# A change to a kernel

A Trainium2 kernel in Tile. Each change is traced through the code before it is run; then its result is given, and at the end why.

## The inputs

The reference program's inputs, by name, type and shape:

~~~text
x: float32 [2, 1024, 256]
ctx_1024: float32 [2, 64, 256]
mask_BxSxS2_bk1: bool [2, 1024, 64]
L0_attn_w_q: float32 [16, 256, 64]
L0_attn_w_k: float32 [16, 256, 64]
L0_attn_w_v: float32 [16, 256, 64]
L0_attn_w_o: float32 [1024, 256]
L0_xattn_W_kv: float32 [256, 512]
L0_xattn_b_kv: float32 [512]
L0_xattn_W_q: float32 [256, 256]
L0_xattn_b_q: float32 [256]
L0_xattn_W1: float32 [256, 1024]
L0_xattn_b1: float32 [1024]
L0_xattn_W2: float32 [1024, 256]
L0_xattn_b2: float32 [256]
L0_ffn_Wr: float32 [256, 8]
L0_ffn_br: float32 [8]
L0_ffn_W1: float32 [8, 256, 1024]
L0_ffn_b1: float32 [8, 1024]
L0_ffn_W2: float32 [8, 1024, 256]
L0_ffn_b2: float32 [8, 256]
L1_attn_W_qkv: float32 [256, 768]
L1_attn_b_qkv: float32 [768]
L1_attn_W_proj: float32 [256, 256]
L1_attn_b_proj: float32 [256]
L1_xattn_wq: float32 [256, 256]
L1_xattn_wk: float32 [256, 256]
L1_xattn_wv: float32 [256, 256]
L1_xattn_wo: float32 [256, 256]
L1_ffn_clip_x: float32 [1]
L1_ffn_clip_down: float32 [1]
L1_ffn_w_gate: float32 [704, 256]
L1_ffn_w_up: float32 [704, 256]
L1_ffn_w_down: float32 [256, 704]
~~~

## The kernel

This version passes the check below. Parts that the changes do not touch are left out, as marked.

~~~python
from contextlib import ExitStack
import concourse.bass as bass
import concourse.tile as tile
from concourse import mybir, bass_isa
from concourse.masks import make_identity
from concourse._compat import with_exitstack
F32 = mybir.dt.float32
BF16 = mybir.dt.bfloat16
U8 = mybir.dt.uint8
F32R = mybir.dt.float32r
I32 = mybir.dt.int32
AF = mybir.ActivationFunctionType
ALU = mybir.AluOpType
AX = mybir.AxisListType
P = 128
B, S, D = 2, 1024, 256
T = B * S
NG = 4
GT = T // NG
SK = 64
E = 8
EPS = 1e-5
QMAX = 127.0
MAGIC = 12582912.0
R_XK, R_XQ, R_XB1, R_MB1, R_LQ, R_LK = 0, 2, 4, 12, 76, 78
class Decoder:
    def __init__(self, ctx, tc, t):
        self.ctx, self.tc, self.nc, self.t = ctx, tc, tc.nc, t
        self.n_evac = 0
        pool = lambda name, bufs, **kw: ctx.enter_context(tc.tile_pool(name=name, bufs=bufs, **kw))
        self.const = pool("const", 1)
        self.wp = pool("weights", 5)
        self.xp = pool("x", 6)
        self.rp = pool("r", 4)
        self.sm = pool("small", 4)
        self.ps_s = pool("ps_s", 2, space=bass.MemoryType.PSUM)
        self.ps_t = pool("ps_t", 3, space=bass.MemoryType.PSUM)
        self.ps_a = pool("ps_a", 1, space=bass.MemoryType.PSUM)
    def wide(self):
        return self.ps_s.tile([P, 2, 512], F32, tag="s", name="wide")
    def bank(self):
        return self.ps_t.tile([P, 512], F32, tag="t", name="bank")
    def acc(self):
        return self.ps_a.tile([P, 512], F32, tag="a", name="acc")
    def evac(self, out, in_, scale=None, by=None):
        nc = self.nc
        if by is None:
            self.n_evac += 1
            by = nc.vector if self.n_evac % 2 else nc.scalar
        if by is nc.vector:
            if scale is None:
                nc.vector.tensor_copy(out, in_)
            else:
                nc.vector.tensor_scalar(out, in_, scale, None, ALU.mult)
        elif scale is None:
            nc.scalar.copy(out, in_)
        else:
            nc.scalar.activation(out, in_, AF.Copy, scale=scale)
    def weight(self, src, parts, cols):
        w = self.wp.tile([P, 2048], F32, tag="w", name="w")
        v = w[:, : parts * cols].rearrange("p (a c) -> p a c", a=parts)
        if src is not None:
            self.nc.sync.dma_start(v, src)
        return v
    def setup(self):
        nc, t, const = self.nc, self.t, self.const
        self.ident = const.tile([P, P], F32, name="ident")
        make_identity(nc, self.ident)
        self.identb = const.tile([P, P], BF16, name="identb")
        nc.vector.tensor_copy(self.identb, self.ident)
        self.nhalf = const.tile([P, 4], F32, name="nhalf")
        nc.gpsimd.memset(self.nhalf, -0.5)
        self.x = []
        for g in range(NG):
            xg = self.xp.tile([P, 4, D], F32, tag="x", name="xg")
# ... lines 76 to 80 left out
        rows = const.tile([P, P], F32, name="rows")
# ... lines 82 to 91 left out
        ps = self.bank()
        nc.tensor.transpose(ps[:, 0:P], rows, self.ident)
        self.cols = const.tile([P, P], F32, name="cols")
        nc.vector.tensor_copy(self.cols, ps[:, 0:P])
        def row(name, src, n):
            r = const.tile([P, n], F32, name=name)
            q.dma_start(r, src.partition_broadcast(P))
            return r
# ... lines 100 to 104 left out
        self.clip = const.tile([P, 2], F32, name="clip")
        q.dma_start(self.clip[:, 0:1], t["L1_ffn_clip_x"].partition_broadcast(P))
        q.dma_start(self.clip[:, 1:2], t["L1_ffn_clip_down"].partition_broadcast(P))
        self.mb2 = const.tile([E, D], F32, name="mb2")
        q.dma_start(self.mb2, t["L0_ffn_b2"])
        ctxn = const.tile([P, D], F32, name="ctxn")
        q.dma_start(ctxn, t["ctx_1024"].rearrange("b s d -> (b s) d"))
        ps = self.bank()
        for c in range(2):
            nc.tensor.transpose(ps[:, c * P : (c + 1) * P], ctxn[:, c * P : (c + 1) * P], self.ident)
        self.ctxT = const.tile([P, 2, P], F32, name="ctxT")
        nc.vector.tensor_copy(self.ctxT.rearrange("p a c -> p (a c)"), ps[:, 0 : 2 * P])
    def transposed(self, xg):
        nc = self.nc
        xT = self.xp.tile([P, 2, GT], F32, tag="xT", name="xT", bufs=5)
        for c in range(2):
            ps = self.bank()
            for i in range(4):
                nc.tensor.transpose(
                    ps[:, i * P : (i + 1) * P], xg[:, i, c * P : (c + 1) * P], self.ident
                )
            self.evac(xT[:, c, :], ps)
        return xT
    def layernorm(self, r, by=None):
        x = self.xp.tile([P, 4, D], F32, tag="x", name="xg")
        self.normalise(x, r, range(4), by)
        return x
    def normalise(self, x, r, tiles, by=None):
        nc = self.nc
        n = len(tiles)
        mv = self.sm.tile([P, 4, 2], F32, tag="mv", name="mv")
        for k, i in enumerate(tiles):
            st = self.sm.tile([P, 6], F32, tag="st", name="st")
            nc.vector.bn_stats(st, r[:, i, :])
            nc.vector.bn_aggr(mv[:, k, :], st)
        ve = self.sm.tile([P, 4], F32, tag="ve", name="ve")
        nc.vector.tensor_scalar(ve[:, 0:n], mv[:, 0:n, 1], EPS, None, ALU.add)
        rstd = self.sm.tile([P, 4], F32, tag="rstd", name="rstd")
        nc.gpsimd.tensor_tensor(rstd[:, 0:n], ve[:, 0:n], self.nhalf[:, 0:n], ALU.pow)
        if by is nc.scalar:
            off = self.sm.tile([P, 4], F32, tag="off", name="off")
# ... lines 146 to 157 left out
    def projected(self, aT, wo, nchunk, i0):
        ps = self.acc().rearrange("p (i d) -> p i d", i=2)
        for i in range(2):
            for c in range(nchunk):
                self.nc.tensor.matmul(
                    ps[:, i, :], lhsT=aT[:, c, (i0 + i) * P : (i0 + i + 1) * P], rhs=wo[:, c, :],
                    start=c == 0, stop=c == nchunk - 1,
                )
        return ps
    def l0_attn(self):
        nc, t = self.nc, self.t
        NP = 8
        xT = [self.transposed(x) for x in self.x]
        wo = self.weight(t["L0_attn_w_o"].rearrange("(g p) d -> p g d", p=P), NP, D)
        with ExitStack() as s:
            pool = lambda n, k: s.enter_context(self.tc.tile_pool(name=n, bufs=k))
            pwp, qkp, vp, pp, aop = pool("wqkv", 2), pool("qk", 4), pool("v", 2), pool("p", 5), pool("ao", 9)
            wqkv, qk, vals, aT = {}, {}, {}, {}
            def load(u):
                w = wqkv[u] = pwp.tile([P, 3, 2, P], F32, tag="wqkv", name="wqkv")
                for k, name in enumerate(("w_q", "w_k", "w_v")):
                    for c in range(2):
                        nc.sync.dma_start(
                            w[:, k, c, :].rearrange("p (h k) -> p h k", k=64),
                            t["L0_attn_" + name][
                                2 * (u % NP) : 2 * (u % NP) + 2, c * P : (c + 1) * P, :
                            ].rearrange("h p k -> p h k"),
                        )
            def project(u, k, blk):
                if blk == 0:
                    qk[u, k] = qkp.tile([P, S], F32, tag="qk", name="qk")
# ... lines 189 to 198 left out
            def values(u, half):
                if half == 0:
                    vals[u] = vp.tile([P, 8, P], F32, tag="v", name="v")
                ps = self.bank().rearrange("p (k c) -> p k c", c=P)
                for k in range(4):
                    for c in range(2):
                        nc.tensor.matmul(
                            ps[:, k, :], lhsT=xT[2 * (u // NP) + half][:, c, k * P : (k + 1) * P],
                            rhs=wqkv[u][:, 2, c, :], start=c == 0, stop=c == 1,
                        )
                self.evac(vals[u][:, 4 * half : 4 * half + 4, :], ps)
            prob = {}
            def scores(n):
# ... lines 212 to 222 left out
                for h in range(2):
                    prob[n, h] = (
                        sc[h], self.sm.tile([P, 1], F32, tag="nm", name="nm"),
                        self.sm.tile([P, 1], F32, tag="sum", name="sum"),
                        pp.tile([P, S], F32, tag="p", name="p"),
                    )
            def most(n, h):
                if n < steps:
                    sc, nm, _, _ = prob[n, h]
                    nc.vector.tensor_reduce(nm, sc, AX.XY, ALU.max, negate=True)
            def exponentials(n, h):
                if n < steps:
                    sc, nm, sum_, p = prob[n, h]
                    nc.scalar.activation(
                        p, sc.rearrange("p a c -> p (a c)"), AF.Exp, bias=nm, accum_out=sum_
                    )
            def normalised(n, h):
                if n < steps:
                    _, _, sum_, p = prob[n, h]
                    rs = self.sm.tile([P, 1], F32, tag="rs", name="rs")
                    nc.vector.reciprocal(rs, sum_)
                    nc.gpsimd.tensor_scalar(p, p, rs, 1.0, ALU.mult, ALU.mult)
            turned = {}
            def turn(n, h):
# ... lines 247 to 258 left out
                return out
            def copy(n, h, half, ps, by):
                self.evac(
                    turned[n // 2, h][:, half * 4 : half * 4 + 4, (n % 2) * P : (n % 2 + 1) * P],
                    ps[half].rearrange("p (k q) -> p k q", q=P), by=by,
                )
            def mix(m):
# ... lines 266 to 276 left out
                if qb == 0:
                    aT[u] = aop.tile([P, S], F32, tag="aoT", name="aoT")
                self.evac(aT[u][:, qb * 256 : (qb + 1) * 256], av[:, 0:256], by=nc.vector)
            res, nxT = {}, [None] * NG
            def output(g, i):
                if i == 0:
                    res[g] = self.rp.tile([P, 4, D], F32, tag="r", name="r")
# ... lines 284 to 295 left out
            def onward(g):
                nxT[g] = self.transposed(self.x[g])
            steps = B * NP * 8
            extra = {}
            def at(n, f, *args):
                extra.setdefault(n, []).append((f, args))
            for u in range(B * NP):
# ... lines 303 to 314 left out
            def others(n):
                for f, args in extra.pop(n, ()):
                    f(*args)
# ... lines 318 to 349 left out
    def l0_xattn(self):
# ... lines 351 to 355 left out
        wr = self.gp.tile([P, 2, E], F32, name="wr")
        nc.sync.dma_start(wr, t["L0_ffn_Wr"].rearrange("(c p) e -> p c e", p=P))
        with ExitStack() as s:
            one = s.enter_context(self.tc.tile_pool(name="xa1", bufs=1))
            two = s.enter_context(self.tc.tile_pool(name="xa2", bufs=2))
            kT = one.tile([P, 2, P], F32, name="xkT")
            v = one.tile([SK, B, D], F32, name="xv")
            qT, prob, pT, oT, hT, res, xT = {}, {}, {}, {}, {}, {}, {}
            def keys():
# ... lines 365 to 371 left out
                for m in range(2):
# ... lines 373 to 375 left out
                    )
            def values():
                ps = self.bank()
                for b in range(B):
                    for c in range(2):
                        nc.tensor.matmul(
                            ps[0:SK, b * D : (b + 1) * D], lhsT=self.ctxT[:, c, b * SK : (b + 1) * SK],
                            rhs=wkv[:, c, D : 2 * D], start=c == 0, stop=c == 1,
                        )
                nc.vector.tensor_tensor(
                    v, ps[0:SK, :].rearrange("p (b d) -> p b d", b=B),
                    self.xbv[0:SK, :].unsqueeze(1).to_broadcast([SK, B, D]), ALU.add,
                )
            def queries(g):
                if g >= NG:
                    return
                res[g] = self.rp.tile([P, 4, D], F32, tag="r", name="r")
# ... lines 393 to 395 left out
                qT[g] = two.tile([P, 2, GT], F32, tag="xqT", name="xqT")
# ... lines 397 to 406 left out
            def softmax(g):
# ... lines 408 to 418 left out
                nm = self.sm.tile([P, 4], F32, tag="nm4", name="nm4")
                nc.vector.tensor_reduce(nm, sc, AX.X, ALU.max, negate=True)
                p = prob[g] = two.tile(wide4, F32, tag="xp", name="xp")
                nc.vector.tensor_tensor(p, sc, nm.unsqueeze(2).to_broadcast(wide4), ALU.add)
                nc.scalar.activation(p, p, AF.Exp)
                sum_ = self.sm.tile([P, 4], F32, tag="sum4", name="sum4")
                nc.vector.tensor_reduce(sum_, p, AX.X, ALU.add)
                rs = self.sm.tile([P, 4], F32, tag="rs4", name="rs4")
                nc.vector.reciprocal(rs, sum_)
                nc.gpsimd.tensor_tensor(p, p, rs.unsqueeze(2).to_broadcast(wide4), ALU.mult)
            def turn(g):
                if g >= NG:
                    return
                ps = self.bank()
                for i in range(4):
                    nc.tensor.transpose(ps[0:SK, i * P : (i + 1) * P], prob[g][:, i, :], self.ident)
                pT[g] = two.tile([SK, GT], F32, tag="xpT", name="xpT")
                self.evac(pT[g], ps[0:SK, :])
            def mix(g):
                if g >= NG:
                    return
                oT[g] = two.tile([P, 2, GT], F32, tag="xoT", name="xoT")
                for m in range(2):
                    ps = self.bank()
                    nc.tensor.matmul(
                        ps, lhsT=v[:, g // 2, m * P : (m + 1) * P], rhs=pT[g], start=True, stop=True
                    )
                    self.evac(oT[g][:, m, :], ps)
            def up(g, f):
                if f == 0:
                    hT[g] = two.tile([P, 8, GT], F32, tag="xhT", name="xhT")
# ... lines 450 to 456 left out
                for k in range(2):
                    nc.scalar.activation(
                        hT[g][:, f + k, :], ps[:, k, :], AF.Gelu,
                        bias=self.cols[:, R_XB1 + f + k : R_XB1 + f + k + 1],
                    )
            def down(g, i):
                ps = self.bank()[:, 0:D]
                for f in range(8):
                    nc.tensor.matmul(
                        ps, lhsT=hT[g][:, f, i * P : (i + 1) * P], rhs=w2[:, f, :],
                        start=f == 0, stop=f == 7,
                    )
                nc.vector.tensor_tensor(res[g][:, i, :], ps, res[g][:, i, :], ALU.add)
                if i == 3:
                    self.x[g] = self.layernorm(res[g])
            def onward(g):
                if g >= 0:
                    xT[g] = self.transposed(self.x[g])
            def logits(g):
# ... lines 476 to 478 left out
                for n in range(4):
                    for c in range(2):
# ... lines 481 to 483 left out
                        )
                at = self.router[g // 2][:, 4 * (g % 2) : 4 * (g % 2) + 4, :]
                nc.vector.tensor_tensor(
                    at, ps, self.br.unsqueeze(1).to_broadcast([P, 4, E]), ALU.add
                )
                nc.vector.tensor_scalar(at, at, 0.5, None, ALU.mult)
            self.router = [self.gp.tile([P, 8, E], F32, name=f"router{b}") for b in range(B)]
            steps = iter(())
            def some():
                for _ in range(3):
                    next(steps, None)
            with self.tc.manual_schedule(engines={mybir.EngineType.PE}):
                with self.tc.high_priority(400):
                    keys()
                    queries(0)
                    values()
                    softmax(0)
                    turn(0)
# ... lines 502 to 531 left out
    def entmax(self, b):
        nc = self.nc
        NT = T // P // B
        full = [P, NT, E]
        xs = self.router[b]
        small = lambda name: self.gp.tile([P, NT], F32, tag=name, name=name)
        mx, lo, dm, tau, f_lo, sum_, pr = map(small, ("mx", "lo", "dm", "tau", "flo", "esum", "pr"))
        u = self.gp.tile(full, F32, tag="u", name="u")
        p = self.gates[b] = self.gp.tile(full, F32, name=f"gates{b}")
        def power(at):
            nc.vector.tensor_tensor(u, xs, at.unsqueeze(2).to_broadcast(full), ALU.subtract)
            nc.vector.scalar_tensor_tensor(p, u, 0.0, u, ALU.max, ALU.mult)
            nc.vector.tensor_reduce(sum_, p, AX.X, ALU.add)
        nc.vector.tensor_reduce(mx, xs, AX.X, ALU.max)
        nc.vector.tensor_scalar(lo, mx, -1.0, None, ALU.add)
        nc.vector.tensor_scalar(dm, mx, -((1.0 / E) ** 0.5), None, ALU.add)
        nc.vector.tensor_tensor(dm, dm, lo, ALU.subtract)
        power(lo)
        nc.vector.tensor_scalar(f_lo, sum_, -1.0, None, ALU.add)
        yield
        for _ in range(25):
            nc.vector.tensor_scalar(dm, dm, 0.5, None, ALU.mult)
            nc.vector.tensor_tensor(tau, lo, dm, ALU.add)
            power(tau)
            nc.vector.scalar_tensor_tensor(pr, sum_, -1.0, f_lo, ALU.add, ALU.mult)
            nc.vector.scalar_tensor_tensor(pr, pr, 0.0, dm, ALU.is_ge, ALU.mult)
            nc.vector.tensor_tensor(lo, lo, pr, ALU.add)
            yield
        nc.vector.reciprocal(sum_, sum_)
# ... lines 561 to 563 left out
    def l0_ffn(self):
        nc, t = self.nc, self.t
        with ExitStack() as s:
            one = s.enter_context(self.tc.tile_pool(name="moe1", bufs=1))
            two = s.enter_context(self.tc.tile_pool(name="moe2", bufs=3))
            ready = self.prepare(s.enter_context(self.tc.tile_pool(name="prep", bufs=1)))
            gT = one.tile([E, T], F32, name="gT")
            accs = {}
            def begin(b):
                for h in (2 * b, 2 * b + 1):
                    ps = self.bank()
                    for i in range(4):
                        nc.tensor.transpose(
                            ps[0:E, i * P : (i + 1) * P], self.gates[b][:, h % 2 * 4 + i, :], self.ident
                        )
                    self.evac(gT[:, h * GT : (h + 1) * GT], ps[0:E, :])
                for g in (2 * b, 2 * b + 1):
                    a = accs[g] = self.rp.tile([P, 4, D], F32, tag="r", name="r")
                    for i in range(0, 4, 2):
                        ps = self.bank().rearrange("p (i d) -> p i d", i=2)
                        for k in range(2):
                            n = g * 4 + i + k
                            nc.tensor.matmul(
                                ps[:, k, :], lhsT=gT[:, n * P : (n + 1) * P], rhs=self.mb2,
                                start=True, stop=True,
                            )
                        nc.vector.tensor_tensor(
                            a[:, i : i + 2, :], ps, self.x[g][:, i : i + 2, :], ALU.add
                        )
            def hidden(e, g, w1):
                hT = two.tile([P, 8, GT], F32, name="mhT")
                for f in range(0, 8, 2):
# ... lines 596 to 602 left out
                    for k in range(2):
                        col = R_MB1 + e * 8 + f + k
                        bias = self.cols[:, col : col + 1]
                        if f == 0 and k == 0:
                            nc.vector.tensor_scalar(
                                hT[:, f + k, :], ps[:, k, :], bias, 0.0, ALU.add, ALU.max
                            )
                        else:
                            nc.scalar.activation(hT[:, f + k, :], ps[:, k, :], AF.Relu, bias=bias)
                return hT
            def gather(e, g, hT, w2):
                if g not in accs:
                    begin(g // 2)
                for i in range(0, 4, 2):
                    ps = self.projected(hT, w2, 8, i)
                    for k in range(2):
                        a = accs[g][:, i + k, :]
                        gate = self.gates[g // 2][:, g % 2 * 4 + i + k, e : e + 1]
                        nc.vector.scalar_tensor_tensor(a, ps[:, k, :], gate, a, ALU.mult, ALU.add)
            last = None
            steps = self.entmax(1)
            for e in range(E):
                w1 = self.weight(t["L0_ffn_W1"][e].rearrange("(c p) f -> p c f", p=P), 2, 4 * D)
                w2 = self.weight(t["L0_ffn_W2"][e].rearrange("(f p) d -> p f d", p=P), 8, D)
                for g in range(NG):
                    hT = hidden(e, g, w1)
# ... lines 629 to 636 left out
            for _ in ready:
                pass
            for g in range(NG):
                self.x[g] = self.layernorm(accs[g])
            self.xT = [self.transposed(x) for x in self.x]
    def l1_attn(self):
        nc, t = self.nc, self.t
        w = self.weight(t["L1_attn_W_qkv"].rearrange("(c p) o -> p c o", p=P), 2, 3 * D)
        wo = self.weight(t["L1_attn_W_proj"].rearrange("(c p) o -> p c o", p=P), 2, D)
        with ExitStack() as s:
            pool = lambda n, k: s.enter_context(self.tc.tile_pool(name=n, bufs=k))
            one, qkp, stp, rawp = pool("la1", 1), pool("qk", 1), pool("st", 2), pool("raw", 1)
            eye = one.tile([P, 32], F32, name="eye32")
            nc.vector.tensor_reduce(
                eye, self.ident.rearrange("p (j c) -> p c j", c=32), AX.X, ALU.add
            )
            sel = {}
            for name, at in (("qh", (0, 2)), ("ql", (1, 3)), ("kh", (0, 1)), ("kl", (2, 3))):
                f = self.weight(None, 1, P)[:, 0, :]
                nc.gpsimd.memset(f, 0.0)
                for k in at:
                    nc.gpsimd.tensor_copy(
                        f.rearrange("p (a k i) -> p a k i", a=2, k=4)[:, :, k, :],
                        eye.rearrange("p (a i) -> p a i", a=2),
                    )
                sel[name] = one.tile([P, P], F32R, name=f"selr_{name}")
                nc.vector.tensor_copy(sel[name], f)
            ones = one.tile([P, P], F32R, name="onesr")
            f = self.weight(None, 1, P)[:, 0, :]
            nc.gpsimd.memset(f, 1.0)
            nc.vector.tensor_copy(ones, f)
            cz = one.tile([P, 4, 4, 32], F32, name="cz")
            nc.gpsimd.memset(cz, 0.0)
            parts = {}
            def project(b, m, name, blk):
                lo, bias = (0, R_LQ) if name == "q" else (D, R_LK)
                if blk == 0:
                    parts[name] = [qkp.tile([P, S], F32R, tag=name + half, name=name + half) for half in "hl"]
                cols = slice(blk * 512, (blk + 1) * 512)
                ps = self.bank()
                for c in range(2):
                    nc.tensor.matmul(
                        ps, lhsT=w[:, c, lo + m * P : lo + (m + 1) * P],
                        rhs=self.xT[2 * b + blk][:, c, :], start=c == 0, stop=c == 1,
                    )
                both = self.wp.tile([P, 2 * S], F32, tag="w", name="w")
                x, top = both[:, :512], both[:, 512:S].bitcast(I32)
                nc.scalar.activation(
                    x, ps, AF.Identity, bias=self.cols[:, bias + m : bias + m + 1]
                )
                nc.vector.tensor_scalar(top, x.bitcast(I32), -4096, None, ALU.bitwise_and)
                hi, rest = parts[name]
                nc.gpsimd.tensor_copy(hi[:, cols], top.bitcast(F32))
                nc.gpsimd.tensor_tensor(rest[:, cols], x, top.bitcast(F32), ALU.subtract)
            vals = {}
            def values(b, k):
                if k == 0:
                    vals[b] = qkp.tile([P, 8, 288], F32, tag="v", name="v", bufs=2)
                    nc.gpsimd.memset(vals[b], 1.0)
                heads = vals[b][:, :, 0:272].rearrange("p k (h i) -> p k h i", i=17)
                ps = self.bank().rearrange("p (i c) -> p i c", c=D)
                for i in range(2):
                    kt = 2 * k + i
                    for c in range(2):
                        nc.tensor.matmul(
                            ps[:, i, :], lhsT=self.xT[2 * b + kt // 4][:, c, (kt % 4) * P : (kt % 4 + 1) * P],
                            rhs=w[:, c, 2 * D : 3 * D], start=c == 0, stop=c == 1,
                        )
                for i in range(2):
                    nc.vector.tensor_tensor(
                        heads[:, 2 * k + i, :, 0:16], ps[:, i, :].rearrange("p (h i) -> p h i", i=16),
                        self.lbv.rearrange("p (h i) -> p h i", i=16), ALU.add,
                    )
            stack = {}
            def stacks(b, jp, name, blk):
                j = jp % 4
                rows = slice(32 * j, 32 * j + 32)
                if blk == 0:
                    stack[b, jp, name] = stp.tile([P, S], F32R, tag=name, name=f"{name}st", bufs=4)
                ps = self.bank()
                cols = slice(blk * 512, (blk + 1) * 512)
                for k, half in enumerate("hl"):
                    nc.tensor.matmul(
                        ps, lhsT=sel[name + half][rows, :], rhs=parts[name][k][rows, cols],
                        start=k == 0, stop=k == 1,
                    )
                self.evac(stack[b, jp, name][:, cols], ps, by=nc.scalar)
            steps = [(b, quad, qb) for b in range(B) for quad in range(4) for qb in range(2)]
            most, shift = {}, {}
            def maxima(u):
                if u >= 16 * len(steps):
                    return
                n, k = u // 16, u % 16 // 8
                qt, kb = divmod(u % 8, 2)
                b, quad, qb = steps[n]
                jp = 2 * quad + k
                if u % 16 == 0:
                    most[n] = self.sm.tile([P, 2, 4, 4], F32, tag="most", name="most")
                q0 = qb * 512 + qt * P
                sc = [self.bank(), self.bank()]
                for a in range(2):
                    rows = slice(64 * a, 64 * a + 64)
                    nc.tensor.matmul(
                        sc[a], lhsT=stack[b, jp, "q"][rows, q0 : q0 + P],
                        rhs=stack[b, jp, "k"][rows, kb * 512 : (kb + 1) * 512], start=True, stop=True,
                    )
                for a in range(2):
                    h = 2 * k + a
                    nc.vector.tensor_reduce(
                        most[n][:, kb, qt, h : h + 1], sc[a], AX.X, ALU.max, negate=True
                    )
            def shifts(n):
                if n >= len(steps):
                    return
                nm = self.sm.tile([P, 4, 4], F32, tag="nm8", name="nm8")
                nc.vector.tensor_tensor(nm, most[n][:, 0], most[n][:, 1], ALU.min)
                hi = self.sm.tile([P, 4, 4], F32R, tag="nmh", name="nmh")
                nc.vector.tensor_copy(hi, nm)
                nc.vector.tensor_copy(cz[:, :, :, 0], hi.bitcast(F32))
                nc.vector.tensor_tensor(cz[:, :, :, 1], nm, hi.bitcast(F32), ALU.subtract)
                ps = self.bank()
                for qt in range(4):
                    nc.tensor.transpose(
                        ps[:, qt * P : (qt + 1) * P], cz[:, qt].rearrange("p a c -> p (a c)"), self.ident
                    )
                shift[n] = stp.tile([P, 512], F32R, tag="c", name="c")
                self.evac(shift[n], ps)
            def products(n, kt):
                b, quad, qb = steps[n]
                ps = [self.wide(), self.wide()]
                for k in range(2):
                    q, keys = (stack[b, 2 * quad + k, name] for name in "qk")
                    for a in range(2):
                        rows = slice(64 * a, 64 * a + 64)
                        nc.tensor.matmul(
                            ps[k][:, a, :], lhsT=keys[rows, kt * P : (kt + 1) * P],
                            rhs=q[rows, qb * 512 : (qb + 1) * 512], start=True, stop=False,
                        )
                for h in range(4):
                    rows = slice(32 * h, 32 * h + 32)
                    nc.tensor.matmul(
                        ps[h // 2][:, h % 2, :], lhsT=ones[rows, :], rhs=shift[n][rows, :],
                        start=False, stop=True,
                    )
                slot = self.weight(None, 2, S)
                for k in range(2):
                    nc.scalar.activation(
                        slot[:, k, :], ps[k].rearrange("p a q -> p (a q)"), AF.Exp, scale=0.25
                    )
                return n, kt, slot.rearrange("p k (a q) -> p (k a) q", a=2)
            mixed = {}
            def mix(n, kt, pT):
                b, quad, qb = steps[n]
                if kt == 0:
                    mixed[n] = self.acc()
                for a in range(4):
                    h, o = 4 * quad + a, 32 * a
                    nc.tensor.matmul(
                        mixed[n][o : o + 32, :], lhsT=vals[b][:, kt, 17 * h : 17 * h + 32], rhs=pT[:, a, :],
                        start=kt == 0, stop=kt == 7, tile_position=(0, o),
                    )
            raw, tok = {}, {}
            def taken(n):
                raw[n] = rawp.tile([P, 512], F32, tag="raw", name="raw")
                self.evac(raw[n], mixed.pop(n), by=nc.scalar)
            def quotient(n):
                b, quad, qb = steps[n]
                if quad == 0:
                    tok[b, qb] = self.rp.tile([P, 4, D], F32, tag="r", name="r").rearrange(
# ... lines 806 to 808 left out
                for qt in range(4):
                    nc.tensor.transpose(
                        ps[:, qt].rearrange("p h i -> p (h i)"), raw[n][:, qt * P : (qt + 1) * P], self.ident
                    )
                rz = self.sm.tile([P, 4, 4], F32, tag="rz", name="rz")
                nc.vector.reciprocal(rz, ps[:, :, :, 16])
                nc.vector.tensor_tensor(
                    tok[b, qb][:, :, quad, :].rearrange("p t (h i) -> p t h i", i=16), ps[:, :, :, 0:16],
                    rz.unsqueeze(3).to_broadcast([P, 4, 4, 16]), ALU.mult,
                )
            aT, nxT = {}, [None] * NG
            def turned(g):
                a_tok = tok[g // 2, g % 2]
                aT[g] = self.weight(None, 2, GT)
                for c in range(2):
                    ps = self.bank()
                    for i in range(4):
                        nc.tensor.transpose(
                            ps[:, i * P : (i + 1) * P],
                            a_tok[:, i, 2 * c : 2 * c + 2, :].rearrange("p a i -> p (a i)"), self.ident,
                        )
                    self.evac(aT[g][:, c, :], ps)
            def output(g):
                r = self.rp.tile([P, 4, D], F32, tag="r", name="r")
                nc.gpsimd.tensor_tensor(
                    r, self.x[g], self.lbp.unsqueeze(1).to_broadcast([P, 4, D]), ALU.add
                )
                for i in range(0, 4, 2):
# ... lines 837 to 843 left out
                    rv = r[:, i : i + 2, :]
                    nc.vector.tensor_tensor(rv, ps, rv, ALU.add)
                self.x[g] = self.layernorm(r)
            def onward(g):
                nxT[g] = self.transposed(self.x[g])
            extra = {}
            def at(unit, f, *args):
                extra.setdefault(unit, []).append((f, args))
            last = 8 * len(steps)
            both = [(name, blk) for name in "qk" for blk in range(2)]
            for n, (b, quad, qb) in enumerate(steps):
                first = 8 * n
                if qb == 0:
                    for i, (name, blk) in enumerate(both):
                        if quad % 2 == 0:
                            at(first - 22 + i, project, b, quad // 2, name, blk)
                        for k in range(2):
                            at(first - 17 + 4 * k + i, stacks, b, 2 * quad + k, name, blk)
                    if quad == 0:
                        for k in range(4):
                            at(first - 18 + k, values, b, k)
                at(first - 1, shifts, n)
                at(first + 8, taken, n)
                at(first + 9, quotient, n)
                if quad == 3:
                    g = 2 * b + qb
                    at(first + 10, turned, g)
                    at(first + 11, output, g)
                    at(first + 15, onward, g)
            def others(unit):
                for f, args in extra.pop(unit, ()):
                    f(*args)
            with self.tc.manual_schedule(engines={mybir.EngineType.PE}):
                for unit in range(-22, -9):
                    others(unit)
                for unit in range(-9, 0):
                    maxima(2 * unit + 18)
                    others(unit)
                    maxima(2 * unit + 19)
                late = None
                for unit in range(last + 1):
                    maxima(2 * unit + 18)
                    now = products(*divmod(unit, 8)) if unit < last else None
                    maxima(2 * unit + 19)
                    if late:
                        mix(*late)
                    late = now
                    others(unit)
                for unit in sorted(extra):
                    others(unit)
            self.xT = nxT
    def rounded(self, out, v, by, tail):
        nc = self.nc
        nc.vector.tensor_scalar(v, v, by, QMAX, ALU.mult, ALU.min)
        nc.vector.tensor_scalar(v, v, -QMAX - 1.0, MAGIC, ALU.max, ALU.add)
        tail.tensor_scalar(out, v, -MAGIC, 1.0, ALU.add, ALU.mult)
    def prepare(self, tmp):
        nc, t, late = self.nc, self.t, self.late
        H = 16
        mask = tmp.tile([P, T // P, SK], U8, name="mask")
        nc.sync.dma_start(mask, t["mask_BxSxS2_bk1"].rearrange("b (n p) k -> p (b n) k", p=P))
        self.keep = late.tile([P, T // P, SK], U8, name="keep")
        nc.vector.tensor_scalar(self.keep, mask, 0.0, None, ALU.is_equal)
        self.ofhead = late.tile([P, 8], F32, name="ofhead")
        nc.vector.tensor_reduce(
            self.ofhead, self.ident.rearrange("p (h i) -> p h i", i=16), AX.X, ALU.add
        )
        yield
        wT = {}
        for name in ("wq", "wo", "wk", "wv"):
            w = tmp.tile([P, 2, D], F32, tag="lxw", name="lxw")
            nc.sync.dma_start(w, t["L1_xattn_" + name].rearrange("(o p) d -> p o d", p=P))
            ps = self.bank()
            for d in range(2):
                for o in range(2):
                    k = 2 * d + o
                    nc.tensor.transpose(
                        ps[:, k * P : (k + 1) * P], w[:, o, d * P : (d + 1) * P], self.ident
                    )
            pool = late if name in ("wq", "wo") else tmp
            v = pool.tile([P, 2, D], F32, tag=f"lx{name}T", name=f"lx{name}T")
            self.evac(v.rearrange("p a c -> p (a c)"), ps)
            wT[name] = v
            yield
        self.lxwqT, self.lxwoT = wT["wq"], wT["wo"]
        ps = self.bank()
# ... lines 930 to 935 left out
        self.lxkT = late.tile([P, 2, P], F32, name="lxkT")
        self.evac(self.lxkT.rearrange("p a c -> p (a c)"), ps[:, 0 : 2 * P])
        yield
        twice = tmp.tile([P, 2, B, 2, SK], F32, name="twice")
# ... lines 940 to 943 left out
        ps = self.bank()
# ... lines 945 to 951 left out
        self.vblk = late.tile([P, B, 8, 2, 17], F32, name="vblk")
        nc.gpsimd.memset(self.vblk, 0.0)
        for k in range(2):
            rows = slice(k * SK, (k + 1) * SK)
            nc.gpsimd.memset(self.vblk[rows, :, :, k, 16:17], 1.0)
            for b in range(B):
                nc.vector.tensor_copy(
# ... lines 959 to 963 left out
        def scales(w, n, name):
            sc = late.tile([P, 2, n], F32, name=name)
            nc.vector.tensor_reduce(sc[:, 0, :], w, AX.X, ALU.max, apply_absolute_value=True)
            nc.vector.tensor_scalar(sc[:, 0, :], sc[:, 0, :], 1.0 / QMAX, None, ALU.mult)
            nc.vector.reciprocal(sc[:, 1, :], sc[:, 0, :])
            return sc[:, 0, :], sc[:, 1, :]
        def turned(out, ps_parts):
            ps = self.ps_t.tile([P, 1024], BF16, tag="t", name="bankb")
            rows = 0
            for at, src in ps_parts:
                rows = src.shape[1]
                nc.tensor.transpose(ps[0:rows, at : at + P], src, self.identb)
            n = len(ps_parts) * P
            self.evac(out, ps[0:rows, 0:n])
        self.wgu = []
        for name in ("w_gate", "w_up"):
            w = self.weight(None, NI, D)
            nc.gpsimd.memset(w[:, NI - 1, :], 1.0)
            src = t["L1_ffn_" + name]
            nc.sync.dma_start(w[:, 0:5, :], src[0 : 5 * P, :].rearrange("(c p) d -> p c d", p=P))
            nc.sync.dma_start(w[0:last, 5, :], src[5 * P : self.I, :])
            sc, rc = scales(w, NI, f"sc_{name}")
            yield
            wq = tmp.tile([P, NI * D], BF16, tag="fwq", name="fwq").rearrange("p (c d) -> p c d", d=D)
            for c in range(NI):
                self.rounded(wq[:, c, :], w[:, c, :], rc[:, c : c + 1], nc.gpsimd)
                if c % 3 == 2:
                    yield
            wT = late.tile([P, 2, NI * P], BF16, name=f"{name}T")
            for d in range(2):
                turned(wT[:, d, :], [(c * P, wq[:, c, d * P : (d + 1) * P]) for c in range(NI)])
                yield
            self.wgu.append((wT, sc))
        w = self.weight(None, 2, self.I)
        nc.sync.dma_start(w, t["L1_ffn_w_down"].rearrange("(c p) i -> p c i", p=P))
        sd, rc = scales(w, 2, "sc_w_down")
        yield
        wq = tmp.tile([P, NI * D], BF16, tag="fwq", name="fwq")[:, 0 : 2 * self.I].rearrange("p (c i) -> p c i", c=2)
        for c in range(2):
            self.rounded(wq[:, c, :], w[:, c, :], rc[:, c : c + 1], nc.gpsimd)
            yield
        self.wdT = late.tile([P, NI, D], BF16, name="wdT")
        for c in range(NI):
            n = P if c < NI - 1 else last
            turned(self.wdT[0:n, c, :], [(d * P, wq[:, d, c * P : c * P + n]) for d in range(2)])
            if c % 2:
                yield
        ones = tmp.tile([P, P], F32, name="ones")
        nc.gpsimd.memset(ones, 1.0)
        ps = self.bank()
        for d in range(2):
            dg = tmp.tile([P, P], F32, tag="dg", name="dg")
            nc.vector.tensor_scalar(dg, self.ident, sd[:, d : d + 1], None, ALU.mult)
            nc.tensor.matmul(
                ps[:, d * P : (d + 1) * P], lhsT=ones, rhs=dg, start=True, stop=True
            )
        self.srow = late.tile([P, D], F32, name="srow")
        self.evac(self.srow, ps[:, 0:D])
        self.sig = late.tile([P, 2], F32, name="sig")
        nc.scalar.activation(self.sig, self.clip, AF.Sigmoid)
    def l1_xattn(self):
        nc = self.nc
        H, NT = 16, T // P
        kblk = self.weight(None, 4, 512).rearrange("p (b m) (h k) -> p b m h k", b=B, k=SK)
        blk = [P, 8, SK]
        for b in range(B):
            for m in range(2):
                nc.vector.tensor_tensor(
                    kblk[:, b, m],
                    self.lxkT[:, m, b * SK : (b + 1) * SK].unsqueeze(1).to_broadcast(blk),
                    self.ofhead.unsqueeze(2).to_broadcast(blk), ALU.mult,
                )
        self.xm = self.late.tile([P, 2 * NG], F32, name="xm")
        with ExitStack() as s:
            pool = lambda n, k: s.enter_context(self.tc.tile_pool(name=n, bufs=k))
# ... lines 1039 to 1041 left out
            def queries(g):
                qT[g] = qp.tile([P, 2, GT], F32, tag="lxqT", name="lxqT")
                for m in range(2):
                    ps = self.bank()
                    for c in range(2):
                        nc.tensor.matmul(
                            ps, lhsT=self.lxwqT[:, c, m * P : (m + 1) * P], rhs=self.xT[g][:, c, :],
                            start=c == 0, stop=c == 1,
                        )
                    self.evac(qT[g][:, m, :], ps, 0.25)
            def softmax(n):
                if n >= NT:
                    return
                g, i = divmod(n, 4)
                p = pp.tile(wide, F32, tag="lxp", name="lxp")
                nc.gpsimd.memset(p, -1e10)
                ps = self.wide()
                for m in range(2):
                    nc.tensor.matmul(
                        ps[:, m, :], lhsT=qT[g][:, m, i * P : (i + 1) * P],
                        rhs=kblk[:, g // 2, m].rearrange("p h k -> p (h k)"), start=True, stop=True,
                    )
                nc.vector.copy_predicated(
# ... lines 1065 to 1067 left out
                nm = self.sm.tile([P, H], F32, tag="lxnm", name="lxnm")
                nc.vector.tensor_reduce(nm, p, AX.X, ALU.max, negate=True)
                nc.gpsimd.tensor_tensor(p, p, nm.unsqueeze(2).to_broadcast(wide), ALU.add)
                nc.scalar.activation(p, p, AF.Exp)
                prob[n] = p
            def turn(n):
                p = prob.pop(n)
                turned[n] = ptp.tile([P, 8, P], F32, tag="lxpT", name="lxpT")
                for half in range(2):
                    ps = self.bank()
                    for k in range(4):
                        m = half * 4 + k
                        nc.tensor.transpose(
                            ps[:, k * P : (k + 1) * P],
                            p[:, 2 * m : 2 * m + 2, :].rearrange("p h k -> p (h k)"), self.ident,
                        )
                    self.evac(
                        turned[n][:, half * 4 : half * 4 + 4, :], ps.rearrange("p (k q) -> p k q", q=P),
                        by=nc.vector if half else nc.scalar,
                    )
            def mix(n):
# ... lines 1089 to 1091 left out
                for m in range(8):
                    nc.tensor.matmul(
                        ps[:, 2 * m : 2 * m + 2, :], lhsT=turned[n][:, m, :],
                        rhs=self.vblk[:, n // 8, m].rearrange("p a i -> p (a i)"), start=True, stop=True,
                    )
                rz = self.sm.tile([P, H], F32, tag="lxrz", name="lxrz")
                nc.vector.reciprocal(rz, ps[:, :, 16])
                tok[n] = op.tile([P, D], F32, tag="lxtok", name="lxtok")
# ... lines 1100 to 1103 left out
            def back(n):
                if not 0 <= n < NT:
                    return
                ps = self.bank()
                for c in range(2):
                    nc.tensor.transpose(
                        ps[:, c * P : (c + 1) * P], tok[n][:, c * P : (c + 1) * P], self.ident
                    )
                tokT[n] = op.tile([P, 2, P], F32, tag="lxtokT", name="lxtokT")
                self.evac(tokT[n].rearrange("p c q -> p (c q)"), ps[:, 0:D], by=nc.scalar)
            def output(n):
# ... lines 1115 to 1117 left out
                if i == 0:
                    res[g] = self.rp.tile([P, 4, D], F32, tag="r", name="r")
# ... lines 1120 to 1125 left out
                if i == 2:
                    new[g] = self.xp.tile([P, 4, D], F32, tag="x", name="xg")
# ... lines 1128 to 1150 left out
    I, NI = 704, 6
    def l1_ffn(self, out):
        nc = self.nc
        NI, last = self.NI, self.I - 5 * P
        rows = lambda c: P if c < NI - 1 else last
        (wgT, sg), (wuT, su) = self.wgu
        with ExitStack() as s:
            pool = lambda n, k: s.enter_context(self.tc.tile_pool(name=n, bufs=k))
            one, two = pool("lf1", 1), pool("lf2", 2)
            def whole_scale(parts, k, name):
                sc = one.tile([P, 4], F32, name=name)
# ... lines 1162 to 1173 left out
            magic = one.tile([P, 1], F32, name="magic")
            nc.gpsimd.memset(magic, MAGIC)
            ones = one.tile([1, P], F32, name="onesrow")
            nc.gpsimd.memset(ones, 1.0)
            h = one.tile([P, NI, T], F32, name="h")
            hm = one.tile([P, NI * NG], F32, name="hm")
# ... lines 1180 to 1183 left out
            def integers(out, v):
                nc.vector.tensor_scalar(out, v, MAGIC + QMAX, MAGIC, ALU.min, ALU.subtract)
                nc.vector.tensor_scalar(out, out, -QMAX - 1.0, None, ALU.max)
            def quantised(g):
                v = self.rp.tile([P, 4, D], F32, tag="r", name="r")
                xq = two.tile([P, 4, D], BF16, name="xq")
# ... lines 1190 to 1193 left out
                xqT = two.tile([P, 2, GT], BF16, name="xqT")
                for c in range(2):
                    ps = self.ps_t.tile([P, 1024], BF16, tag="t", name="bankb")
# ... lines 1197 to 1203 left out
            for g in range(NG):
                now = xqT
                for c in range(NI):
# ... lines 1207 to 1214 left out
                    sl = two.tile([P, GT], F32, name="sl", bufs=3)
# ... lines 1216 to 1230 left out
            for g in range(NG):
# ... lines 1232 to 1246 left out
                r = self.rp.tile([P, 4, D], F32, tag="r", name="r")
# ... lines 1248 to 1252 left out
    def store(self, out, g, x):
        b, h = divmod(g, 2)
        self.nc.sync.dma_start(
            out[b, h * GT : (h + 1) * GT, :].rearrange("(i p) d -> p i d", p=P), x
        )
@with_exitstack
def kernel_body(ctx: ExitStack, tc: tile.TileContext, t, out):
    d = Decoder(ctx, tc, t)
    d.setup()
    d.l0_attn()
    d.late = ctx.enter_context(tc.tile_pool(name="late", bufs=1))
    with tc.tile_pool(name="gate", bufs=1) as d.gp:
        d.gates = {}
        d.l0_xattn()
        d.l0_ffn()
    d.l1_attn()
    d.l1_xattn()
    d.l1_ffn(out)
_INS = [
# ... lines 1272 to 1280 left out
def kernel(**inputs):
# ... lines 1282 to 1286 left out
    for name in _INS:
        a = np.ascontiguousarray(inputs[name])
        arrays[f"in_{name}"] = a
        t[name] = nc.dram_tensor(
            f"in_{name}", a.shape, mybir.dt.from_np(a.dtype), kind="ExternalInput"
        ).ap()
    out = nc.dram_tensor("out_0", (B, S, D), F32, kind="ExternalOutput").ap()
# ... lines 1294 to 1298 left out
~~~

## The check

Each version is built for the chip and then run in the instruction-level simulator with its race detector on. The run must end, and the outputs must be finite and agree with the reference within bounds. A version can fail by a data race, a semaphore race, a deadlock, NaN or inf, wrong values, a read of memory that it has not written, or a refusal by the build. The simulator fills memory that was never written with NaN and refuses most reads of bytes that still belong to an earlier tile. Tile gives a tile its slot at its first write; tiles of one tag take their slots in the order in which the code first writes them, while other ready work may be reordered; a deadlock over slots is found when the kernel is built.

## Change 1, to the kernel above

~~~diff
--- before.py
+++ after.py
@@ -646,25 +646,14 @@
         with ExitStack() as s:
             pool = lambda n, k: s.enter_context(self.tc.tile_pool(name=n, bufs=k))
             one, qkp, stp, rawp = pool("la1", 1), pool("qk", 1), pool("st", 2), pool("raw", 1)
-            eye = one.tile([P, 32], F32, name="eye32")
-            nc.vector.tensor_reduce(
-                eye, self.ident.rearrange("p (j c) -> p c j", c=32), AX.X, ALU.add
-            )
-            sel = {}
-            for name, at in (("qh", (0, 2)), ("ql", (1, 3)), ("kh", (0, 1)), ("kl", (2, 3))):
+            pick = []
+            for k in range(2):
                 f = self.weight(None, 1, P)[:, 0, :]
                 nc.gpsimd.memset(f, 0.0)
-                for k in at:
-                    nc.gpsimd.tensor_copy(
-                        f.rearrange("p (a k i) -> p a k i", a=2, k=4)[:, :, k, :],
-                        eye.rearrange("p (a i) -> p a i", a=2),
-                    )
-                sel[name] = one.tile([P, P], F32R, name=f"selr_{name}")
-                nc.vector.tensor_copy(sel[name], f)
-            ones = one.tile([P, P], F32R, name="onesr")
-            f = self.weight(None, 1, P)[:, 0, :]
-            nc.gpsimd.memset(f, 1.0)
-            nc.vector.tensor_copy(ones, f)
+                for a in range(k, 4, 2):
+                    nc.gpsimd.memset(f[32 * a : 32 * a + 32, :], 1.0)
+                pick.append(one.tile([P, P], F32R, name=f"pick{k}"))
+                nc.vector.tensor_copy(pick[k], f)
             cz = one.tile([P, 4, 4, 32], F32, name="cz")
             nc.gpsimd.memset(cz, 0.0)
             parts = {}
@@ -708,19 +697,15 @@
                         self.lbv.rearrange("p (h i) -> p h i", i=16), ALU.add,
                     )
             stack = {}
-            def stacks(b, jp, name, blk):
-                j = jp % 4
-                rows = slice(32 * j, 32 * j + 32)
-                if blk == 0:
-                    stack[b, jp, name] = stp.tile([P, S], F32R, tag=name, name=f"{name}st", bufs=4)
-                ps = self.bank()
-                cols = slice(blk * 512, (blk + 1) * 512)
-                for k, half in enumerate("hl"):
-                    nc.tensor.matmul(
-                        ps, lhsT=sel[name + half][rows, :], rhs=parts[name][k][rows, cols],
-                        start=k == 0, stop=k == 1,
-                    )
-                self.evac(stack[b, jp, name][:, cols], ps, by=nc.scalar)
+            def stacks(b, jp, name):
+                st = stack[b, jp, name] = stp.tile([P, S], F32R, tag=name, name=f"{name}st", bufs=4)
+                for a in range(2):
+                    at = 32 * (jp % 4) + 16 * a
+                    for i, half in enumerate((0, 1, 0, 1) if name == "q" else (0, 0, 1, 1)):
+                        nc.sync.dma_start(
+                            st[64 * a + 16 * i : 64 * a + 16 * i + 16, :].bitcast(F32),
+                            parts[name][half][at : at + 16, :].bitcast(F32),
+                        )
             steps = [(b, quad, qb) for b in range(B) for quad in range(4) for qb in range(2)]
             most, shift = {}, {}
             def maxima(u):
@@ -772,12 +757,13 @@
                             ps[k][:, a, :], lhsT=keys[rows, kt * P : (kt + 1) * P],
                             rhs=q[rows, qb * 512 : (qb + 1) * 512], start=True, stop=False,
                         )
-                for h in range(4):
-                    rows = slice(32 * h, 32 * h + 32)
-                    nc.tensor.matmul(
-                        ps[h // 2][:, h % 2, :], lhsT=ones[rows, :], rhs=shift[n][rows, :],
-                        start=False, stop=True,
-                    )
+                for a in range(2):
+                    for k in range(2):
+                        rows = slice(64 * k, 64 * k + 64)
+                        nc.tensor.matmul(
+                            ps[k][:, a, :], lhsT=pick[a][rows, :], rhs=shift[n][rows, :],
+                            start=False, stop=True,
+                        )
                 slot = self.weight(None, 2, S)
                 for k in range(2):
                     nc.scalar.activation(
@@ -856,12 +842,13 @@
                 if qb == 0:
                     for i, (name, blk) in enumerate(both):
                         if quad % 2 == 0:
-                            at(first - 22 + i, project, b, quad // 2, name, blk)
+                            at(first - 26 + i, project, b, quad // 2, name, blk)
+                    for i, name in enumerate("qk"):
                         for k in range(2):
-                            at(first - 17 + 4 * k + i, stacks, b, 2 * quad + k, name, blk)
+                            at(first - 20 + 2 * k + i, stacks, b, 2 * quad + k, name)
                     if quad == 0:
                         for k in range(4):
-                            at(first - 18 + k, values, b, k)
+                            at(first - 22 + k, values, b, k)
                 at(first - 1, shifts, n)
                 at(first + 8, taken, n)
                 at(first + 9, quotient, n)
@@ -874,7 +861,7 @@
                 for f, args in extra.pop(unit, ()):
                     f(*args)
             with self.tc.manual_schedule(engines={mybir.EngineType.PE}):
-                for unit in range(-22, -9):
+                for unit in range(-26, -9):
                     others(unit)
                 for unit in range(-9, 0):
                     maxima(2 * unit + 18)
~~~

### Trace

1. Hunks in order.
- Hunk 1: removes `eye`, four `sel` tiles and `ones`; adds two F32R tiles `pick0`, `pick1` in pool `la1`, each built in a `w`-tag tile by GpSimd memsets and a VectorE copy.
- Hunk 2: `stacks` loses two matmuls, a `bank()` and a ScalarE `evac` per block. It now issues 8 SBUF-to-SBUF DMAs of [16, 1024] from `parts[name][half]` into `st`, both sides `.bitcast(F32)`. Tags `q`, `k` (bufs=4), `qh`, `ql`, `kh`, `kl` (bufs=1).
- Hunk 3: the shift matmuls in `products` use 64-row operands `pick[a][rows]`, `shift[n][rows]` into `ps[k][:, a, :]`.
- Hunk 4: `project` moves to `first-26+i`, `stacks` to `first-20+2k+i`, `values` to `first-22+k`.
- Hunk 5: the prologue starts at unit -26.

2. Does the DMA layout equal the old one? `eye[p, c]` was 1 where p%32 = c. `sel` column a*64+k*16+i picked source row 32j+16a+i for k in `at`. For q: hi at k=0,2, lo at k=1,3; for k: hi at 0,1, lo at 2,3. New: destination `64*a+16*i`, source `32*(jp%4)+16*a`, halves `(0,1,0,1)` and `(0,0,1,1)`. For jp=1, a=1, i=3, name q: rows 48:64 of lo go to rows 112:128. For jp=7, a=1: rows 112:128, inside the tile. All 128 rows and 1024 columns of `st` are written. The layout matches.

3. Is `pick` right? `pick0` has ones in rows 0:32 and 64:96, `pick1` in rows 32:64 and 96:128, zeros elsewhere from `memset(f, 0.0)`. The memsets start at partitions 0, 32, 64, 96 and only write, each core on its own partitions. `shift[n]` holds head h in rows 32h and 32h+1, zeros in the rest from `cz`. For k=1, a=1: rows 64:128, `pick1` is zero on 64:96 and one on 96:128, so head 3 is added into `ps[1][:,1,:]`, as `ps[h//2][:, h%2]` did. Zero times a finite shift adds nothing. Both operands are F32R tiles written by engine copies and start at the same partition.

4. PSUM row tiles in `products`. Call the banks (k,a). Order: (0,0) rows 0:64, (0,1) rows 64:128, (1,0) rows 0:64, (1,1) rows 64:128, then new (0,0) rows 0:64, (1,0) rows 64:128, (0,1) rows 0:64, (1,1) rows 64:128. The Trainium skill, PSUM page, states that different row tiles must not write one bank at once. Adjacent pairs always differ in bank. Bank (1,0) is written from rows 0:64 as matmul 3 and from rows 64:128 as matmul 6; matmul 5 uses rows 0:64 in between and follows 3 on the same rows, and matmul 6 starts after 5. Bank (0,1): matmul 2 on rows 64:128, matmul 7 on rows 0:64; matmul 4 reuses rows 64:128 after 2 and starts before 7. Matmuls start and end in program order, so each cross-tile pair is separated by a matmul on the earlier one's rows. No overlap follows from the printed order. `start=True` comes once per bank, so the bits stay set for the add.

5. Code order of `project` and `stacks`. n=0: project at -26..-23 (q0, q1, k0, k1), stacks at -20 (jp0 q), -19 (jp0 k), -18 (jp1 q), -17 (jp1 k). n=2 (first 16): stacks jp2, jp3 at -4..-1. n=4 (first 32): project m=1 at 6..9, after the last m=0 read at -1; stacks at 12..15. n=6: stacks at 28..31; n=8 (b=1): project at 38..41. n=14: stacks at 92..95 read parts from project at 70..73. Every `stacks` sees both blocks of the right `parts`. The range from -26 covers the earliest unit.

6. First use of a stack: `maxima(u)` for step n begins at unit 8n-9. n=0 at -9, stacks done by -17; n=4 at 23, stacks at 12..15. The dictionary keys exist.

7. Slots of tags `q` and `k`, four each. jp0..3 fill them. jp4 q at unit 12 takes jp0's slot, whose last readers are `products` of n=1, units 8..15. The DMA on the sync queue waits for unit 15's matmuls. Do those depend on anything behind it? Units 12..15 need `w` slots, `shift[1]`, `wide` banks and the jp2/jp3 maxima; none comes from the sync queue after unit 12. PE is ordered by hand, but no PE instruction reads jp4 before unit 23. `project` for n=8 at unit 38 needs the parts slot, freed by the stacks DMAs of units 28..31, which wait for jp2/jp3 release at unit 31, earlier than 38. Its `both` tile holds one of five `w` slots meanwhile, beside `w`, `wo` and two exp slots. No cycle.

8. `vals`, bufs=2: b=0 at -22, b=1 at 42..45; two tiles, two slots. Closed. SBUF use falls: four `sel`, `eye` and `ones` go, two `pick` come.

9. Removed waits: the old evac ordered stack writes through ScalarE. Now Tile tracks the DMA writes into `st` and reads of `parts` by tile history; bitcast keeps tensor and bytes. The eight DMAs write disjoint partitions. No race is evident.

10. Legality of the DMA into an F32R tile. `st` is `stp.tile([P, S], F32R, ...)` and is consumed by matmuls as F32R in `maxima` and `products`. The Trainium skill, DMA page, states that a float32r destination always casts and that casting is SWDGE only; the `.bitcast(F32)` on both sides turns the DMA into a plain F32 copy, so the sync queue is allowed on that count. The consequence is that the writer of these bytes produces F32, not F32R. Every F32R matmul operand in the passing code is written by an engine under the F32R type: `nc.vector.tensor_copy(sel[name], f)`, `nc.gpsimd.tensor_copy(hi[:, cols], top.bitcast(F32))`, `self.evac(shift[n], ps)`. Even constant ones go through an F32 scratch and a copy into the F32R tile instead of a direct memset, which points to float32r being a rounded format whose producer has to emit it. Here a matmul reads as F32R bytes whose last writer is an F32 DMA. The values are already rounded, since `parts` is F32R, so numerically nothing changes. Whether the build for the chip accepts an F32 producer for an F32R matmul operand, the Trainium skill does not say.

11. Weighing. Layout, `pick`, ordering, slots and PSUM flags close in steps 2 to 9. The open item is step 10: the F32R operand now has an F32-typed DMA as producer, against a pattern the kernel follows everywhere else at extra cost. If this is checked, it is met at build time, before any simulation, on every schedule. Behind it rank a bank conflict report for matmuls 3/6 or 2/7 of step 4, which is only possible, and otherwise a pass. The forecast is a refusal by the build, with real uncertainty, because the rule is inferred from the code's pattern.

Verdict before the run: the build refuses it (chance of passing: 40 in 100).

### Result

The version failed with a data race.

~~~text
PsumBankConflict: PSUM bank conflict (core 0): PE WRITE(wide_12445) and the earlier PE WRITE(wide_12445) both use PSUM bank 2, partitions 0-31, and nothing orders them: the earlier instruction is PE instruction #6266 and engine PE is only synchronized with PE instructions through #6260. PSUM collision: two Tensor Engine matmuls from different row tiles (stationary operands at SBUF partitions 0 and 64, tiling mode 64x128) write the same PSUM bank quadrant (partitions 0-127 and 0-127) without ordering. The PE array runs different row tiles of one tiling mode concurrently; on trn2 this is NRT error 1004 (PSUM_COLLISION) at 4 or more fp32 columns per matmul and silently wrong sums at 1-2 columns.
Prior Instruction I-12448 :  PE Matmult out=[dt.float32@wide_12445_set:[[1024, 128], [1, 512]]] in=[dt.float32r@qst_12261_set:[[1024, 64], [1, 512]], dt.float32r@kst_12270_set:[[1024, 64], [1, 128]]] start_tensor_calc=True stop_tensor_calc=False tile_size=(64, 128) tile_position=(0, 0) 
Current Instruction I-12451 :  PE Matmult out=[dt.float32@wide_12445_set:[[1024, 128], [1, 512]]] in=[dt.float32r@c_12421_set+32768:[[512, 64], [1, 512]], dt.float32r@pick0_12165_set+8192:[[128, 64], [1, 128]]] start_tensor_calc=False stop_tensor_calc=True tile_size=(64, 128) tile_position=(64, 0) 
~~~

## Trying a fix

Step 4 of the trace names the pair, bank (1,0) by matmuls 3 and 6, but takes program order for separation. In the message, I-12448 writes `wide_12445` from `tile_position=(0, 0)`: `keys[rows]` with a=0, k=1. I-12451 adds to that bank from (64, 0): its offsets 32768 = 64*512 in the shift tile and 8192 = 64*128 in `pick0` are partition 64. The change's `rows = slice(64 * k, 64 * k + 64)` sets this off, because the scores into `ps[k][:, a, :]` use `64 * a`. Bank (0,1) has the same slip mirrored. Queue order does not separate row tiles, and PE is synchronized only through #6260. A repair can put head 2k+a's shift inside rows 64a. Permuting the heads where `most` is filled does so without extra matmuls or waits.

~~~diff
--- before.py
+++ after.py
@@ -727,5 +727,5 @@
                     )
                 for a in range(2):
-                    h = 2 * k + a
+                    h = 2 * a + k
                     nc.vector.tensor_reduce(
                         most[n][:, kb, qt, h : h + 1], sc[a], AX.X, ALU.max, negate=True
@@ -760,7 +760,7 @@
                 for a in range(2):
                     for k in range(2):
-                        rows = slice(64 * k, 64 * k + 64)
-                        nc.tensor.matmul(
-                            ps[k][:, a, :], lhsT=pick[a][rows, :], rhs=shift[n][rows, :],
+                        rows = slice(64 * a, 64 * a + 64)
+                        nc.tensor.matmul(
+                            ps[k][:, a, :], lhsT=pick[k][rows, :], rhs=shift[n][rows, :],
                             start=False, stop=True,
                         )
~~~

Head 2k+a now lies at shift row 64a+32k, and `pick[k]` has its ones there, so each bank gets the right shift from the row tile that wrote its scores. `shifts` treats all four positions alike, and `mix` reads heads from `ps[k][:, a, :]`, so nothing else must be permuted. Tile counts and slots stay as they were. The remaining risk is a second fault behind this first conflict, in the new stack DMAs or their ordering; a pass is more likely. Chance of passing: 87 in 100.

The patched version passed the check.

The run confirms that, with scores and shift of each bank on the rows of one `a`, the conflict is gone and the values agree; the patched version was not run on a chip. The patch cures the fault and adds no order. It gives up nothing of the change: the stack DMAs, `pick` and four 64-row shift matmuls stay. The two hunks were tested only together. The printed code shows no other place to mend.

## Why change 1 failed

The deciding rule comes from the Trainium skill, "PSUM — Partial Sum Buffer", and the message agrees: row tiles of one tiling mode must not write one bank without synchronization. Before the change the shift matmuls used 32-row operands, another tiling mode than the scores' 64 rows, which likely protected them. That page reports error 1004 measured on trn2 for such writes at 4 or more fp32 columns, and these have 512, so a chip is at risk too (not run).

The trace in hindsight. Step 4 had both pairs, 3/6 and 2/7, and closed them with "No overlap follows from the printed order." It assumed that matmul 5 starts only once matmul 3 has finished writing. The Trainium skill, "TensorE: Matmul & The Clock Gate", states that starts and ends are each in program order, but also that one matmul's drain overlaps the next one's fill and that row tiles start about 4 ns apart. Matmul 6 can therefore start while 3 drains. The printed `64 * a` against `64 * k` for one `ps[k][:, a, :]`, both 64 rows, was enough for a data race forecast.

Step 10 inferred a build refusal from a coding pattern, and step 11 ranked it first. The build accepted the `.bitcast(F32)` DMAs, and the patched version keeps them. Step 3 is wrong that the memsets at partitions 32, 64 and 96 write "each core on its own partitions". The Q7 cores are counted from the start partition of the operand, so core 0 writes partitions 32 to 47 in the memset that starts at 32, where core 2 wrote them in `memset(f, 0.0)`. Such a pair needs a wait between its two instructions. The message does not name it, and the patched version, which keeps these memsets, passed. Steps 2 and 5, on the layout and the unit numbers, hold.

To carry over. When a change alters the partition range of a matmul that writes a PSUM bank, list the row tile and tile size of every matmul writing that bank. Two row tiles of one tiling mode that write the same 32-partition quadrant of the bank need synchronization, and other matmuls issued in between do not supply it.
